# A change to a kernel

A Trainium2 kernel in raw Bass. Each change is traced through the code before it is run; then its result is given, and at the end why.

## The inputs

From the reference program:

~~~python
kernel_name = 'mk_gnn_resnorm_d4_gnn_r8_1c951b'
~~~

The reference program's inputs, by name, type and shape:

~~~text
x: float32 [12500, 32]
src: int32 [400000]
dst: int32 [400000]
edge_attr_3: float32 [400000, 3]
edge_weight: float32 [400000]
L0_gnn_W: float32 [32, 32]
L0_gnn_b: float32 [32]
L1_gnn_w: float32 [4, 32, 32]
L1_gnn_fc_w: float32 [1, 64]
L1_gnn_fc_b: float32 [1]
L1_gnn_bias: float32 [32]
L3_gnn_w1: float32 [1, 64]
L3_gnn_b1: float32 [64]
L3_gnn_w2: float32 [64, 384]
L3_gnn_b2: float32 [384]
~~~

## The kernel

This version passes the check below. Parts that the changes do not touch are left out, as marked.

~~~python
from contextlib import ExitStack, contextmanager
from math import pi, sqrt
import concourse.bass as bass
from concourse import mybir
F32 = mybir.dt.float32
I32 = mybir.dt.int32
U16 = mybir.dt.uint16
BF16 = mybir.dt.bfloat16
ALU = mybir.AluOpType
ACT = mybir.ActivationFunctionType
AX = mybir.AxisListType
P = 128
# ... lines 13 to 15 left out
HEADS = 4
# ... lines 17 to 21 left out
PER = 4
GROUP = P * PER
SLOTS = 4
# ... lines 25 to 29 left out
HALVES, PIECE, COLUMNS = PIECES["by_dst"], GROUP // PIECES["by_dst"], PER // PIECES["by_dst"]
# ... lines 31 to 34 left out
FAR = 40
SRC_AT = F + 1 + HEADS
# ... lines 37 to 39 left out
BATCH = 7
# ... lines 41 to 44 left out
CONV = MUL + 5 * BLOCK
# ... lines 46 to 56 left out
SRC_DEEP = 8
SRC_PASSES = TURNS["by_src"] * SLOTS // SRC_DEEP
class Memory:
    pass
class Steps:
# ... lines 62 to 66 left out
    def step(self, instruction):
        instruction.then_inc(self.semaphore, 1)
        self.n += 1
        return self.n
    def wait(self, n=None):
        self.engine.wait_ge(self.semaphore, self.n if n is None else n)
def spread(ap, axis, n):
    ap = ap.unsqueeze(axis)
    shape = list(ap.shape)
    shape[axis] = n
    return ap.broadcast_to(shape)
def loop(engine, first, end):
    return engine.bass.Fori(first, end, engines=[engine.engine], head_slot={engine.engine: 0})
# ... lines 80 to 89 left out
def setup(nc, k):
    with stage(nc, k) as ctx:
# ... lines 92 to 97 left out
        def _(pool):
            pool.iota(k.iota[:], pattern=[[1, P]], base=0, channel_multiplier=0,
                      allow_small_or_imprecise_dtypes=True).then_inc(made, 1)
            pool.iota(k.piece_no[:], pattern=[[1, TCOLS]], base=0, channel_multiplier=TCOLS,
                      allow_small_or_imprecise_dtypes=True).then_inc(made, 1)
            pool.memset(k.ident[:], 0.0).then_inc(cleared, 1)
# ... lines 104 to 107 left out
            pool.affine_select(out=k.ident[:], in_=k.ident[:], compare_op=ALU.not_equal, fill=1.0,
# ... lines 109 to 113 left out
        def _(dve):
            dve.memset(k.x[:, BINS - 1, :], 0.0).then_inc(padded, 1)
            dve.wait_ge(made, 6)
            dve.tensor_scalar(k.half_less[:], k.iota[:], -1.0, 0.5, ALU.mult, ALU.add).then_inc(padded, 1)
# ... lines 118 to 137 left out
def pack_edges(nc, k, q):
    CHUNKS = 5
    CHUNK = COLS // CHUNKS
    with stage(nc, k) as ctx:
# ... lines 142 to 148 left out
        sums = ctx.enter_context(nc.psum_tensor("dst_sums", [P, 2, 512], F32))
# ... lines 150 to 187 left out
        def _(pool):
# ... lines 189 to 192 left out
            pool.memset(tail[:, :, SRC_AT], -1.0).then_inc(tail_made, 1)
# ... lines 194 to 256 left out
def sort_memory(nc, ctx, name):
    def sb(n, shape, dt=F32):
        return ctx.enter_context(nc.sbuf_tensor(f"{name}_{n}", shape, dt))
    q = Memory()
    q.bins, q.mine = sb("bins", [P, COLS], BF16), sb("mine", [P, COLS], U16)
    q.signs = sb("signs", [P, BINS + 1])
    q.count, q.total, q.start, q.first = (sb(n, [P, BINS]) for n in ("count", "total", "start", "first"))
# ... lines 264 to 270 left out
def cut_bins(dve, s, k, q):
    s.step(dve.tensor_scalar(k.place_i[:], k.place_i[:], P.bit_length() - 1, None, ALU.logical_shift_right))
    s.wait()
    s.step(dve.tensor_copy(q.bins[:], k.place_i[:]))
    s.wait()
def count_bins(act, k, q, steps, first=0, end=BINS + 1):
    with loop(act, first, end) as b:
        act.sem_clear(steps)
        act.activation(q.mine[:].bitcast(BF16), q.bins[:], ACT.Sign, bias=k.half_less[:, bass.ds(b, 1)],
# ... lines 280 to 289 left out
def make_table(dve, s, k, q, sums, name):
# ... lines 291 to 298 left out
    s.step(dve.scalar_tensor_tensor(q.first[:], q.start[:], -1.0, sums[:, 1, 0:BINS], ALU.add, ALU.add))
# ... lines 300 to 314 left out
    s.step(dve.tensor_tensor(q.passed[:], spread(q.last_piece[:, 0:BINS - 1], 1, TCOLS),
                             spread(k.piece_no[:], 2, BINS - 1), ALU.is_le))
# ... lines 317 to 319 left out
    s.step(dve.tensor_tensor(q.passed[:], q.passed[:], spread(q.pieces[:, 0:BINS - 1], 1, TCOLS), ALU.mult))
# ... lines 321 to 328 left out
    s.step(dve.tensor_tensor(q.passed[:, :, 0:6], spread(q.bin_of[:], 2, 6),
                             spread(k.iota[:, PER_BANK:6 * PER_BANK + 1:PER_BANK], 1, TCOLS), ALU.is_ge))
# ... lines 331 to 346 left out
def mark_bin(dve, s, q, number):
    s.restart()
    s.step(dve.tensor_tensor(q.mine[:], q.bins[:], number.broadcast_to([P, COLS]), ALU.is_equal))
def rank_bin(dve, s, one, q, first):
    s.wait()
    s.step(dve.tensor_tensor_scan(q.running[:], one.broadcast_to([P, COLS]), q.mine[:],
                                  first, ALU.mult, ALU.add))
# ... lines 354 to 356 left out
def place_bin(dve, s, k, q, b):
    mark_bin(dve, s, q, k.iota[:, bass.ds(b, 1)])
    rank_bin(dve, s, k.ones[:, 0:1], q, q.first[:, bass.ds(b, 1)])
# ... lines 360 to 374 left out
        at = i * RUN + AT[s]
# ... lines 376 to 454 left out
def values(nc, engine, row, first, n, most):
    return nc.values_load_multi_w_load_instructions(
        row[:, bass.ds(first, n)], engines=[engine], min_val=0, max_val=most,
        skip_runtime_bounds_check_because="the table is made within these bounds")[1]
def load_pieces(nc, sp, k, i, s, rows, loaded):
    at = values(nc, mybir.EngineType.SP, k.entry["by_dst"][0:1, 0, :], (i * SLOTS + s) * HALVES, HALVES, EDGES)
# ... lines 461 to 463 left out
def bins_of(nc, engine, k, name, first, n):
    return values(nc, engine, k.entry[name][0:1, 1, :], first, n, BINS - 1)
# ... lines 466 to 484 left out
def weighted_sum(nc, k, table, q):
    width = F + 1
    with stage(nc, k) as ctx:
        def sb(n, shape, dt):
            return [ctx.enter_context(nc.sbuf_tensor(f"weighted_{n}{s}", shape, dt)) for s in range(DEEP)]
# ... lines 490 to 492 left out
        far = sb("far", [P, PER, F], F32)
# ... lines 494 to 498 left out
        extra = ctx.enter_context(nc.psum_tensor("weighted_extra", [P, 512], F32))
        iota = extra[:, 0:P]
        sums = extra[:, P:3 * P].rearrange("p (c n) -> p c n", c=2)
        rows_in = sem("rows_in")
        gathered = sem("gathered")
# ... lines 504 to 554 left out
        def _(pool):
            with loop(pool, 0, PASSES) as i:
                pool.sem_clear(begun)
                for s in range(DEEP):
                    pool.wait_ge(rows_in[s], (i + 1) * (16 * HALVES))
                    pool.sem_inc(begun, 1)
                    for j in range(PER):
                        pool.indirect_dma_start(
                            far[s][:, j, :], None, table,
                            bass.IndirectOffsetOnAxis(ap=rows[s][:, j, 0:1].bitcast(I32), axis=0)
                        ).then_inc(gathered[s], 16)
        @block.vector
        def _(dve):
            own_steps = Steps(dve, own)
            dve.memset(zeros[:], 0.0).then_inc(zeroed, 1)
            dve.tensor_copy(iota, k.iota[:]).then_inc(iota_set, 1)
# ... lines 571 to 578 left out
            def select(i, s, again):
# ... lines 580 to 582 left out
                own_steps.step(dve.tensor_tensor(
                    local.rearrange("p (h j) -> p h j", h=HALVES),
                    rows[s][:, :, 1].rearrange("p (h j) -> p h j", h=HALVES),
                    spread(first_node[:, bass.ds((i * DEEP + s) * HALVES, HALVES)], 2, COLUMNS), ALU.subtract))
# ... lines 587 to 589 left out
                dve.tensor_tensor(hot[s][:], spread(iota, 1, PER), spread(local, 2, P),
                                  ALU.is_equal).then_inc(hot_ready[s], 1)
            def one_turn(i, again, place=None):
                for s in range(DEEP):
                    select(i, s, again)
                    if place is not None:
                        at, step = place * RANKS + s // SLOTS, s % SLOTS
                        if step == 0:
                            mark_bin(dve, sort, q, iota[:, bass.ds(at, 1)])
                        elif step == 1:
                            rank_bin(dve, sort, iota[:, 1:2], q, q.first[:, bass.ds(at, 1)])
# ... lines 601 to 650 left out
        def _(act):
            def weigh(i, s, again):
                act.wait_ge(gathered[s], (i + 1) * (16 * PER))
                if again:
                    act.wait_ge(added[s], i)
                for j in range(PER):
                    last = act.activation(message[s][:, j, 0:F], far[s][:, j, :], ACT.Copy,
# ... lines 658 to 666 left out
            def count(b):
                act.sem_clear(count_steps)
                act.activation(q.mine[:].bitcast(BF16), q.bins[:], ACT.Sign, bias=k.half_less[:, bass.ds(b, 1)],
# ... lines 670 to 689 left out
def hop_sum(nc, k, table):
    name = f"hop_{k.hops}"
    k.hops += 1
    with stage(nc, k) as ctx:
        def sb(n, shape, dt):
            return [ctx.enter_context(nc.sbuf_tensor(f"{name}_{n}{s}", shape, dt)) for s in range(DEEP)]
# ... lines 696 to 698 left out
        far = sb("far", [P, PER, F], F32)
# ... lines 700 to 702 left out
        iota = ctx.enter_context(nc.psum_tensor(f"{name}_iota", [P, 512], F32))[:, 0:P]
        index_ready, gathered, hot_ready, added = (sem(n) for n in ("index_ready", "gathered", "hot_ready", "added"))
# ... lines 705 to 719 left out
        def _(pool):
            with loop(pool, 0, PASSES) as i:
                pool.sem_clear(begun)
                for s in range(DEEP):
                    pool.wait_ge(index_ready[s], i + 1)
                    pool.sem_inc(begun, 1)
                    for j in range(PER):
                        pool.indirect_dma_start(
                            far[s][:, j, :], None, table,
                            bass.IndirectOffsetOnAxis(ap=index[s][:, j:j + 1], axis=0)
                        ).then_inc(gathered[s], 16)
        @block.vector
        def _(dve):
            dve.memset(zeros[:], 0.0).then_inc(zeroed, 1)
            dve.tensor_copy(iota, k.iota[:]).then_inc(iota_set, 1)
            dve.wait_ge(iota_set, 1)
            def one_turn(i, again):
                for s in range(DEEP):
                    if again:
                        dve.wait_ge(added[s], i)
                    dve.tensor_tensor(hot[s][:], spread(iota, 1, PER), spread(k.local[:, group_columns(i, s)], 2, P),
# ... lines 741 to 748 left out
        def _(pe):
            pe.wait_ge(zeroed, 1)
            open_sums(pe, total, zeros)
            with loop(pe, 0, PASSES) as i:
                at = values(nc, mybir.EngineType.PE, k.entry["by_dst"][0:1, 1, :], i * (DEEP * HALVES),
                            DEEP * HALVES, BINS - 1)
                for s in range(DEEP):
                    pe.wait_ge(hot_ready[s], i + 1)
                    pe.wait_ge(gathered[s], (i + 1) * (16 * PER))
                    for j in range(PER):
                        last = pe.matmul(total[:].rearrange("p n c -> p (n c)")[
                                             :, bass.ds(at[s * HALVES + j // COLUMNS] * F, F)],
                                         hot[s][:, j, :], far[s][:, j, :], start=False, stop=False)
                    last.then_inc(added[s], 1)
            close_sums(pe, total, zeros, closed)
def push_rows(nc, k):
    with stage(nc, k) as ctx:
        def sb(n, shape, count, dt=F32):
            return [ctx.enter_context(nc.sbuf_tensor(f"push_{n}{s}", shape, dt)) for s in range(count)]
# ... lines 768 to 809 left out
        def _(pool):
            pool.iota(trash[:], pattern=[[GROUP, DEEP], [1, PER]], base=TRASH, channel_multiplier=PER,
                      allow_small_or_imprecise_dtypes=True).then_inc(numbered, 1)
            pool.iota(node[:], pattern=[[1, 1]], base=0, channel_multiplier=1,
# ... lines 814 to 874 left out
        def _(act):
            act.wait_ge(cleared, DEEP)
            def one_turn(i, again):
                for s in range(DEEP):
# ... lines 879 to 881 left out
                    act.copy(row[s][:, :, SRC_AT], k.source[:, group_columns(i, s)]).then_inc(row_ready[s], 1)
                    act.wait_ge(near_ready[b], nth(i, s) + 1)
                    act.copy(row[s][:, :, 0:SRC_AT], near[:, b, 0:PER * FAR].rearrange("p (j w) -> p j w", w=FAR)[
                        :, :, 0:SRC_AT]).then_inc(near_copied[b], 1)
            all_turns(act, one_turn)
def project_parts(nc, k, ctx, name, source, depth, weights, width, finish):
# ... lines 888 to 905 left out
    def tensor(pe):
        with loop(pe, 0, BINS // BATCH) as i:
            pe.wait_ge(rows_staged, i + 1)
            for b in range(BATCH):
                last = pe.transpose(turned_ps[0:depth, b * P:(b + 1) * P], staged[:, b, :], k.ident[:])
# ... lines 911 to 935 left out
def normalize_parts(nc, k, ctx, name, before=None, after=None):
# ... lines 937 to 944 left out
    def vector(dve):
# ... lines 946 to 952 left out
        s.step(dve.tensor_tensor(centred[:], k.x[:], spread(mean[:], 2, F), ALU.subtract))
# ... lines 954 to 960 left out
        s.step(dve.tensor_tensor(k.x[:], centred[:], spread(spread_of[:], 2, F), ALU.mult))
# ... lines 962 to 970 left out
def normalize(nc, k, name, before=None, after=None, store=()):
# ... lines 972 to 990 left out
def first_update_parts(nc, k, ctx):
# ... lines 992 to 994 left out
    def finish(dve, s, i, out):
        x = k.x[:, bass.ds(i * BATCH, BATCH), :]
        s.step(dve.tensor_tensor(k.update[:], out, spread(k.b0[:], 1, BATCH), ALU.add))
# ... lines 998 to 1002 left out
    def after(dve, s):
        s.step(dve.tensor_copy(k.degree[:], sums[:, :, F]))
        s.step(dve.tensor_copy(k.far_rows[:, :, 0:F], k.x[:]))
        for half in range(2):
            s.step(dve.tensor_tensor(k.scorer_parts[:], k.w1_by_f[:],
                                     spread(k.fc[:, half * F:(half + 1) * F], 1, HEADS), ALU.mult))
# ... lines 1009 to 1037 left out
def bound_parts(nc, k, ctx):
# ... lines 1039 to 1044 left out
    own, found, in_rows, reduced, shared = (k.sem(n) for n in (
        "bound_steps", "extremes_found", "extremes_in_rows", "extremes_reduced", "extremes_shared"))
    def vector(dve):
        s = Steps(dve, own)
        a_dst = k.far_rows[:, :, F + 1:F + 1 + HEADS].rearrange("p b h -> p h b")
        s.step(dve.tensor_reduce(extremes[:, 0:HEADS], a_dst, AX.X, ALU.max))
        s.step(dve.tensor_reduce(extremes[:, HEADS:], a_dst, AX.X, ALU.min))
        s.wait()
        s.step(dve.tensor_scalar(extremes[:, HEADS:], extremes[:, HEADS:], -1.0, None, ALU.mult))
        s.wait()
        dve.sem_inc(found, 1)
        dve.wait_ge(in_rows, 1)
        s.step(dve.tensor_reduce(extreme[:], turned[0:2 * HEADS, 0:P], AX.X, ALU.max))
        s.wait()
        dve.sem_inc(reduced, 1)
        dve.wait_ge(shared, 1)
        s.step(dve.tensor_copy(extremes[:], overall[:, 0:2 * HEADS]))
        s.wait()
        s.step(dve.tensor_tensor(width[:, 0:HEADS], extremes[:, 0:HEADS], extremes[:, HEADS:], ALU.add))
        s.step(dve.tensor_tensor(reach[:], k.own_score[:], spread(extremes[:, 0:HEADS], 1, BINS), ALU.add))
        s.wait()
        s.step(dve.tensor_reduce(width[:, HEADS:], width[:, 0:HEADS], AX.X, ALU.max))
        terms = k.node_terms[:].rearrange("p (b t) -> p b t", t=2 * HEADS)
        s.step(dve.tensor_copy(terms[:, :, 0:HEADS], k.own_score[:]))
        s.step(dve.scalar_tensor_tensor(terms[:, :, HEADS:], reach[:], 0.2, reach[:], ALU.mult, ALU.max))
        s.wait()
        s.step(dve.tensor_scalar(k.bounded[:], width[:, HEADS:], RANGE, None, ALU.is_le))
        s.wait()
    def tensor(pe):
        pe.wait_ge(found, 1)
        pe.transpose(turned[0:2 * HEADS, 0:P], extremes[:], k.ident[:]).then_inc(in_rows, 1)
        pe.wait_ge(reduced, 1)
        pe.matmul(overall[:, 0:2 * HEADS], extreme[:].broadcast_to([2 * HEADS, P]),
                  k.ident[0:2 * HEADS, 0:2 * HEADS], start=True, stop=True).then_inc(shared, 1)
    return vector, tensor
def attend(nc, k):
    W = F + 1
    def turn(i, slot, of):
        return i * (SRC_DEEP // of) + slot // of + 1
    with stage(nc, k) as ctx:
        def sb(n, shape, dt, count):
            return [ctx.enter_context(nc.sbuf_tensor(f"att_{n}{s}", shape, dt)) for s in range(count)]
        def sem(n, count):
            return [k.sem(f"att_{n}{s}") for s in range(count)]
        far = sb("far", [P, PER, FAR], F32, SRC_DEEP)
        masked = sb("masked", [P, PER, HEADS, P], F32, 2)
        top = sb("top", [P, 4, HEADS], F32, 2)
        node_terms = sb("node_terms", [P, 2 * HEADS], F32, 2)
        rescale = sb("rescale", [P, HEADS], F32, 2)
        scaled = ctx.enter_context(nc.sbuf_tensor("att_scaled", [P, HEADS, W], F32))
        masked_ps = ctx.enter_context(nc.psum_tensor("att_masked_ps", [P, HEADS, PER * P], F32))
        hot_ps = ctx.enter_context(nc.psum_tensor("att_hot_ps", [P, PER * P], F32))
        terms_ps = ctx.enter_context(nc.psum_tensor("att_terms_ps", [P, PER, P], F32))
        part = [ctx.enter_context(nc.psum_tensor(f"att_part{s}", [P, 512], F32)) for s in range(2)]
        gathered, far_free = sem("gathered", SRC_DEEP), sem("far_free", SRC_DEEP)
        hot_ready, absent_ready = sem("hot_ready", 2), sem("absent_ready", 2)
        masked_ready, masked_turned = sem("masked_ready", 2), sem("masked_turned", 2)
        maximum_taken = sem("maximum_taken", 1)[0]
        hot_in_psum, hot_copied = sem("hot_in_psum", 2), sem("hot_copied", 2)
        terms_ready, terms_spread = sem("terms_ready", 2), sem("terms_spread", 2)
        terms_read = sem("terms_read", 1)[0]
        score_ready, share_ready = sem("score_ready", 2), sem("share_ready", 2)
# ... lines 1107 to 1113 stand in the diff
        b_share = sb("b_share", [P, PER, HEADS], F32, SLOTS)
        b_message = sb("b_message", [P, PER, HEADS * W], F32, SLOTS)
        hot, absent = b_hot[0:2], b_hot[2:4]
        hot_turned, local, score, share, message = (
            b[0:2] for b in (b_turned, b_local, b_score, b_share, b_message))
        b_hot_ready, b_hot_in_psum, b_hot_copied = (
            sem("b_hot_ready", SLOTS), sem("b_hot_in_psum", SLOTS), sem("b_hot_copied", SLOTS))
        b_terms_spread, b_terms_read = sem("b_terms_spread", SLOTS), sem("b_terms_read", SLOTS)
        b_score_ready, b_share_ready = sem("b_score_ready", SLOTS), sem("b_share_ready", SLOTS)
        b_message_ready, b_part_ready = sem("b_message_ready", SLOTS), sem("b_part_ready", SLOTS)
        b_terms = [terms_ps, hot_ps[:].rearrange("p (j n) -> p j n", j=PER)]
        block = ctx.enter_context(nc.Block())
        entry, first_node = k.entry["by_src"], k.first_node["by_src"]
        def load_rows(sp):
            for s in range(SRC_DEEP):
                sp.sem_inc(far_free[s], 1)
            with loop(sp, 0, SRC_PASSES) as i:
                at = values(nc, mybir.EngineType.SP, entry[0:1, 0, :], i * SRC_DEEP, SRC_DEEP, EDGES)
                for s in range(SRC_DEEP):
                    sp.wait_ge(far_free[s], i + 1)
                    sp.dma_start(far[s][:], k.rows_by_src[bass.ds(at[s], GROUP), :].rearrange(
                        "(p j) w -> p j w", p=P)).then_inc(gathered[s], 16)
        def general_vector(dve):
            own_steps = Steps(dve, own)
            dve.memset(k.attention[:], 0.0).then_inc(cleared, 1)
            dve.memset(k.maximum[:], -BIG).then_inc(cleared, 1)
            dve.wait_ge(cleared, 2)
            for c in range(2):
                dve.sem_inc(part_free[c], 1)
            def select(i, s):
                c = s % 2
                own_steps.restart()
                dve.wait_ge(gathered[s], (i + 1) * 16)
                own_steps.step(dve.tensor_scalar(local[c][:], far[s][:, :, SRC_AT],
                                                 first_node[:, bass.ds(i * SRC_DEEP + s, 1)], None,
                                                 ALU.subtract))
                own_steps.wait()
                own_steps.step(dve.tensor_tensor(hot[c][:], spread(k.iota[:], 1, PER),
                                                 spread(local[c][:], 2, P), ALU.is_equal))
                own_steps.wait()
                dve.sem_inc(hot_ready[c], 1)
            def mask(i, s):
                c = s % 2
                dve.wait_ge(absent_ready[c], turn(i, s, 2))
                dve.tensor_tensor(masked[c][:], spread(absent[c][:], 2, HEADS),
                                  spread(far[s][:, :, W:W + HEADS], 3, P), ALU.add).then_inc(masked_ready[c], 1)
            def raise_maximum(i, s, at):
                c = s % 2
                own_steps.restart()
                own_score = k.own_score[:].rearrange("p b h -> p (b h)")[:, bass.ds(at * HEADS, HEADS)]
                maximum = k.maximum[:, bass.ds(at * HEADS, HEADS)]
                dve.wait_ge(masked_turned[c], turn(i, s, 2))
                own_steps.step(dve.tensor_reduce(top[c][:, 0, :], masked_ps[:], AX.X, ALU.max))
                own_steps.step(dve.tensor_copy(node_terms[c][:, 0:HEADS], own_score))
                own_steps.wait()
                dve.sem_inc(maximum_taken, 1)
                own_steps.step(dve.tensor_tensor(top[c][:, 1, :], top[c][:, 0, :], own_score, ALU.add))
                own_steps.wait()
                own_steps.step(dve.scalar_tensor_tensor(top[c][:, 2, :], top[c][:, 1, :], 0.2, top[c][:, 1, :],
                                                        ALU.mult, ALU.max))
                own_steps.wait()
                own_steps.step(dve.tensor_tensor(node_terms[c][:, HEADS:2 * HEADS], top[c][:, 2, :], maximum,
# ... lines 1176 to 1183 left out
            def edge_scores(i, s):
# ... lines 1185 to 1187 left out
                own_steps.step(dve.tensor_tensor(score[c][:, 0], terms_ps[:, :, 0:HEADS],
                                                 far[s][:, :, W:W + HEADS], ALU.add))
# ... lines 1190 to 1200 left out
            def messages(i, s):
                c = s % 2
                own_steps.restart()
                dve.wait_ge(share_ready[c], turn(i, s, 2))
                own_steps.step(dve.tensor_tensor(
                    message[c][:].rearrange("p j (h w) -> p j h w", h=HEADS),
                    spread(far[s][:, :, 0:W], 2, HEADS), spread(share[c][:], 3, W), ALU.mult))
                own_steps.wait()
                dve.sem_inc(message_ready[c], 1)
                dve.sem_inc(far_free[s], 1)
            def accumulate(i, s, at):
                c = s % 2
                own_steps.restart()
                sums = k.attention[:, bass.ds(at * (HEADS * W), HEADS * W)]
                own_steps.step(dve.tensor_tensor(scaled[:], sums.rearrange("p (h w) -> p h w", h=HEADS),
                                                 spread(rescale[c][:], 2, W), ALU.mult))
                dve.wait_ge(part_ready[c], turn(i, s, 2))
                own_steps.wait()
                own_steps.step(dve.tensor_tensor(sums, scaled[:].rearrange("p h w -> p (h w)"),
                                                 part[c][:, 0:HEADS * W], ALU.add))
                own_steps.wait()
                dve.sem_inc(part_free[c], 1)
            with loop(dve, 0, SRC_PASSES) as i:
                for s in range(0, SRC_DEEP, 2):
                    at = bins_of(nc, mybir.EngineType.DVE, k, "by_src", i * SRC_DEEP + s, 2)
# ... lines 1226 to 1233 left out
                    messages(i, s)
                    messages(i, s + 1)
                    accumulate(i, s, at[0])
                    accumulate(i, s + 1, at[1])
        def general_tensor(pe):
# ... lines 1239 to 1241 left out
            def turn_hot(i, s):
                c = s % 2
                pe.wait_ge(hot_ready[c], turn(i, s, 2))
                if s:
                    pe.wait_ge(hot_copied[(s - 1) % 2], turn(i, s - 1, 2))
                for j in range(PER):
                    last = pe.transpose(hot_ps[:, j * P:(j + 1) * P], hot[c][:, j, :], k.ident[:])
                last.then_inc(hot_in_psum[c], 1)
            def turn_masked(i, s):
                c = s % 2
                pe.wait_ge(masked_ready[c], turn(i, s, 2))
                pe.wait_ge(maximum_taken, i * SRC_DEEP + s + 1)
                for h in range(HEADS):
                    for j in range(PER):
                        last = pe.transpose(masked_ps[:, h, j * P:(j + 1) * P], masked[c][:, j, h, :],
                                            k.ident[:])
                last.then_inc(masked_turned[c], 1)
            def spread_terms(i, s):
                c = s % 2
                pe.wait_ge(terms_ready[c], turn(i, s, 2))
                pe.wait_ge(hot_copied[c], turn(i, s, 2))
                pe.wait_ge(terms_read, i * SRC_DEEP + s + 1)
                for j in range(PER):
                    last = pe.matmul(terms_ps[:, j, 0:2 * HEADS], hot_turned[c][:, j * P:(j + 1) * P],
                                     node_terms[c][:], start=True, stop=True)
                last.then_inc(terms_spread[c], 1)
            def sum_nodes(i, s):
                c = s % 2
                pe.wait_ge(message_ready[c], turn(i, s, 2))
                pe.wait_ge(part_free[c], turn(i, s, 2))
                for j in range(PER):
                    last = pe.matmul(part[c][:, 0:HEADS * W], hot[c][:, j, :], message[c][:, j, :],
                                     start=(j == 0), stop=(j == PER - 1))
                last.then_inc(part_ready[c], 1)
            with loop(pe, 0, SRC_PASSES) as i:
                for s in range(0, SRC_DEEP, 2):
                    turn_hot(i, s)
                    turn_hot(i, s + 1)
                    turn_masked(i, s)
                    turn_masked(i, s + 1)
                    spread_terms(i, s)
                    spread_terms(i, s + 1)
                    sum_nodes(i, s)
                    sum_nodes(i, s + 1)
        def general_scalar(act):
            def hide(i, s):
                c = s % 2
                act.wait_ge(hot_ready[c], turn(i, s, 2))
                act.activation(absent[c][:], hot[c][:], ACT.Copy, bias=-BIG, scale=BIG).then_inc(absent_ready[c], 1)
            def copy_hot(i, s):
                c = s % 2
                act.wait_ge(hot_in_psum[c], turn(i, s, 2))
                act.copy(hot_turned[c][:], hot_ps[:]).then_inc(hot_copied[c], 1)
            def exponents(i, s):
                c = s % 2
                act.wait_ge(terms_ready[c], turn(i, s, 2))
                act.activation(rescale[c][:], top[c][:, 3, :], ACT.Exp)
                act.wait_ge(score_ready[c], turn(i, s, 2))
                act.activation(share[c][:], score[c][:, 1], ACT.Exp).then_inc(share_ready[c], 1)
            with loop(act, 0, SRC_PASSES) as i:
                for s in range(0, SRC_DEEP, 2):
                    hide(i, s)
                    hide(i, s + 1)
                    copy_hot(i, s)
                    copy_hot(i, s + 1)
                    exponents(i, s)
                    exponents(i, s + 1)
        def bounded_vector(dve):
            steps = Steps(dve, own)
            step, wait = steps.step, steps.wait
            step(dve.memset(k.attention[:], 0.0))
            wait()
# ... lines 1314 to 1324 stand in the diff
                return step(dve.tensor_tensor(b_score[s % SLOTS][:, 0], b_terms[s % 2][:, :, 0:HEADS],
                                              far[s % SRC_DEEP][:, :, W:W + HEADS], ALU.add))
            def leaky_score(s):
                score = b_score[s % SLOTS]
                return step(dve.scalar_tensor_tensor(score[:, 1], score[:, 0], 0.2, score[:, 0], ALU.mult, ALU.max))
            def less_bound(s):
                score = b_score[s % SLOTS]
                return step(dve.tensor_tensor(score[:, 0], score[:, 1], b_terms[s % 2][:, :, HEADS:2 * HEADS],
                                              ALU.subtract))
            def cap_score(s):
                score = b_score[s % SLOTS]
                dve.tensor_scalar(score[:, 1], score[:, 0], 0.0, None, ALU.min).then_inc(b_score_ready[s % SLOTS], 1)
            def messages(i, s):
                b = s % SLOTS
                dve.wait_ge(b_share_ready[b], turn(i, s, SLOTS))
                dve.tensor_tensor(
                    b_message[b][:].rearrange("p j (h w) -> p j h w", h=HEADS),
                    spread(far[s % SRC_DEEP][:, :, 0:W], 2, HEADS), spread(b_share[b][:], 3, W),
                    ALU.mult).then_inc(b_message_ready[b], 1)
            def free_far(i, s):
                dve.wait_ge(b_message_ready[s % SLOTS], turn(i, s, SLOTS))
                dve.sem_inc(far_free[s % SRC_DEEP], 1)
            def bins(first, n):
                return bins_of(nc, mybir.EngineType.DVE, k, "by_src", first, n)
            def accumulate(i, s, at):
# ... lines 1350 to 1406 stand in the diff
            def spread_terms(i, s, at):
                b = s % SLOTS
                pe.wait_ge(b_hot_copied[b], turn(i, s, SLOTS))
                pe.wait_ge(b_terms_read[(s - 2) % SLOTS], turn(i, s, SLOTS))
                for j in range(PER):
                    last = pe.matmul(b_terms[s % 2][:, j, 0:2 * HEADS], b_turned[b][:, j * P:(j + 1) * P],
                                     k.node_terms[:, bass.ds(at * (2 * HEADS), 2 * HEADS)], start=True, stop=True)
                last.then_inc(b_terms_spread[b], 1)
            def sum_nodes(i, s):
                b = s % SLOTS
# ... lines 1417 to 1438 stand in the diff
                b = s % SLOTS
                act.wait_ge(b_hot_in_psum[b], turn(i, s, SLOTS))
                act.copy(b_turned[b][:], masked_ps[:, b, :]).then_inc(b_hot_copied[b], 1)
            def exponents(i, s):
                act.wait_ge(b_score_ready[s % SLOTS], turn(i, s, SLOTS))
                act.activation(b_share[s % SLOTS][:], b_score[s % SLOTS][:, 1],
                               ACT.Exp).then_inc(b_share_ready[s % SLOTS], 1)
            def one_turn(i, first, last):
                for s in range(SRC_DEEP):
                    copy_hot(i, s)
                    if not (first and s < 1):
                        exponents(i, s - 1)
            turns(act, SRC_PASSES, one_turn)
            exponents(SRC_PASSES - 1, SRC_DEEP - 1)
        def bounded(engine):
            return engine.value_load(k.bounded[0:1, 0:1], min_val=0, max_val=1) == 1
        @block.sync
        def _(sp):
            load_rows(sp)
        @block.vector
        def _(dve):
            with dve.If(bounded(dve)):
                bounded_vector(dve)
            with dve.Else():
                general_vector(dve)
        @block.tensor
        def _(pe):
            with pe.If(bounded(pe)):
                bounded_tensor(pe)
            with pe.Else():
                general_tensor(pe)
        @block.scalar
        def _(act):
            with act.If(bounded(act)):
                bounded_scalar(act)
            with act.Else():
                general_scalar(act)
def attention_update(nc, k):
    W = F + 1
    sums = k.attention[:].rearrange("p (b h w) -> p b h w", h=HEADS, w=W)
    def source(dve, s, i, staged):
        part = sums[:, bass.ds(i * BATCH, BATCH), :, :]
        s.step(dve.tensor_scalar(k.denominator[:], part[:, :, :, F], 1e-30, float(HEADS), ALU.max, ALU.mult))
        s.wait()
        s.step(dve.reciprocal(k.share[:], k.denominator[:]))
        s.wait()
        for h in range(HEADS):
            s.step(dve.tensor_tensor(staged[:, :, h * F:(h + 1) * F], part[:, :, h, 0:F],
                                     k.share[:, :, h:h + 1].broadcast_to([P, BATCH, F]), ALU.mult))
    def finish(dve, s, i, out):
        x = k.x[:, bass.ds(i * BATCH, BATCH), :]
        s.step(dve.tensor_tensor(k.update[:], out, spread(k.bias1[:], 1, BATCH), ALU.add))
        s.wait()
        s.step(dve.tensor_tensor(x, x, k.update[:], ALU.add))
    project(nc, k, "heads", source, HEADS * F, k.w1[:], F, finish)
    with stage(nc, k) as ctx:
        degree_ready, root_ready, inverse_ready = (k.sem(n) for n in ("degree_ready", "root_ready", "inverse_ready"))
        block = ctx.enter_context(nc.Block())
        @block.vector
        def _(dve):
            dve.tensor_scalar(k.degree[:], k.degree[:], 1.0, None, ALU.add).then_inc(degree_ready, 1)
            dve.wait_ge(root_ready, 1)
# ... lines 1501 to 1506 left out
    def after(dve, s):
        s.step(dve.scalar_tensor_tensor(k.hop_rows[:], k.x[:], 0.0, spread(k.inverse[:], 2, F),
                                        ALU.max, ALU.mult))
    normalize(nc, k, "norm1", after=after, store=[(k.hop_dram[0], k.hop_rows)])
def between_hops(nc, k):
    sums = k.sums[:].rearrange("p (b w) -> p b w", w=F + 1)[:, :, 0:F]
    with stage(nc, k) as ctx:
# ... lines 1514 to 1516 left out
        def _(dve):
            s = Steps(dve, own)
            s.step(dve.tensor_tensor(k.hop_rows[:], k.hop_rows[:], sums, ALU.add))
            for _ in range(2):
                s.wait()
                s.step(dve.tensor_tensor(k.hop_rows[:], k.hop_rows[:], spread(k.inverse[:], 2, F), ALU.mult))
# ... lines 1523 to 1531 left out
def after_hops(nc, k):
    sums = k.sums[:].rearrange("p (b w) -> p b w", w=F + 1)[:, :, 0:F]
    def before(dve, s):
        s.step(dve.tensor_tensor(k.hop_rows[:], k.hop_rows[:], sums, ALU.add))
        s.wait()
        s.step(dve.tensor_tensor(k.hop_rows[:], k.hop_rows[:], spread(k.inverse[:], 2, F), ALU.mult))
# ... lines 1538 to 1583 left out
def convolve(nc, k):
    with stage(nc, k) as ctx:
        def sb(n, shape, count):
            return [ctx.enter_context(nc.sbuf_tensor(f"conv_{n}{s}", shape, F32)) for s in range(count)]
# ... lines 1588 to 1590 left out
        far = sb("far", [P, PER, CONV], SLOTS)
# ... lines 1592 to 1605 left out
        part = [ctx.enter_context(nc.psum_tensor(f"conv_part{s}", [P, 512], F32)) for s in range(2)]
        rows_in, rows_free = sem("rows_in", SLOTS), sem("rows_free", SLOTS)
        gathered, far_free = sem("gathered", SLOTS), sem("far_free", SLOTS)
# ... lines 1609 to 1613 left out
        message_ready, part_ready, part_free = sem("message_ready", 2), sem("part_ready", 2), sem("part_free", 2)
# ... lines 1615 to 1634 left out
        def _(pool):
            for s in range(SLOTS):
                pool.sem_inc(far_free[s], 2)
            def gather(s, columns):
                for j in columns:
                    pool.indirect_dma_start(
                        far[s][:, j, :], None, k.conv_dram,
                        bass.IndirectOffsetOnAxis(ap=rows[s][:, j, 0:1].bitcast(I32), axis=0)
                    ).then_inc(gathered[s], 16)
# ... lines 1644 to 1667 left out
        def _(act):
            for c in range(2):
                act.activation(hidden[c][HIDDEN:P, :, :],
                               k.ident[HIDDEN:P, HIDDEN:HIDDEN + 1].unsqueeze(2).broadcast_to([P - HIDDEN, P, PER]),
# ... lines 1672 to 1684 left out
            def one_turn(i, first, last):
                for s in range(SLOTS):
                    c = s % 2
                    ahead = not (last and s == SLOTS - 1)
                    if ahead:
                        hide(i, s + 1, again=not (first and s == 0))
                    act.wait_ge(gathered[s], (i + 1) * (16 * PER))
                    act.wait_ge(factors_free[c], turn(i, s, 2))
                    act.copy(factors[c][:, :, 0:MUL], far[s][:, :, 0:MUL]).then_inc(copied, 1)
# ... lines 1694 to 1703 left out
                    for j in range(PER):
                        act.activation(away[:, j, :], k.iota[:], ACT.Abs,
# ... lines 1706 to 1708 left out
                    if not (first and s < 2):
# ... lines 1710 to 1719 left out
        def _(pe):
# ... lines 1721 to 1731 left out
            def sum_nodes(i, s):
                c = s % 2
                pe.wait_ge(hot_ready[c], turn(i, s, 2))
                pe.wait_ge(message_ready[c], turn(i, s, 2))
                pe.wait_ge(part_free[c], turn(i, s, 2))
                for j in range(PER):
                    h = j // COLUMNS
                    last = pe.matmul(part[c][:, h * F:(h + 1) * F], hot[c][:, j, :],
                                     message[c][:, j, 0:4, :].rearrange("p a u -> p (a u)"),
                                     start=(j % COLUMNS == 0), stop=(j % COLUMNS == COLUMNS - 1))
                last.then_inc(part_ready[c], 1)
            def one_turn(i, first, last):
                for s in range(SLOTS):
                    if not (last and s == SLOTS - 1):
                        radial(i, s + 1)
                    if not (first and s == 0):
                        sum_nodes(i, s - 1)
            radial(0, 0)
            turns(pe, TURNS["by_dst"], one_turn)
            sum_nodes(TURNS["by_dst"] - 1, SLOTS - 1)
        @block.vector
        def _(dve):
# ... lines 1754 to 1757 left out
            for c in range(2):
                dve.sem_inc(part_free[c], 1)
# ... lines 1760 to 1771 left out
            def direction(s, at):
                return spread(rows[s % SLOTS][:, :, 3 + at:6 + at], 3, MUL)
            def blocks(s, at):
                return far[s][:, :, MUL + at * BLOCK:MUL + (at + 3) * BLOCK].rearrange("p j (o m) -> p j o m", m=BLOCK)
# ... lines 1776 to 1780 left out
            def along_r(s):
                return step(dve.tensor_tensor(vector_out(s), direction(s, 0),
                                              spread(message[s % 2][:, :, 4, :], 2, 3), ALU.mult))
# ... lines 1784 to 1786 left out
            def accumulate(i, s, h, at):
                c = s % 2
                dve.wait_ge(part_ready[c], turn(i, s, 2))
                sums = k.sums[:, bass.ds(at * (F + 1), F)]
                return step(dve.tensor_tensor(sums, sums, part[c][:, h * F:(h + 1) * F], ALU.add))
            def one_group(i, s, before, added):
                c = s % 2
                p = s - 1
                dve.wait_ge(gathered[s], (i + 1) * (16 * PER))
# ... lines 1796 to 1800 left out
                if added:
                    bins = bins_of(nc, mybir.EngineType.DVE, k, "by_dst", (i * SLOTS + s - 2) * HALVES, HALVES)
# ... lines 1803 to 1816 left out
                n_products = step(dve.tensor_tensor(
                    products_a[:], radial_a[:, c].rearrange("p j (q m) -> p j q m", m=2 * MUL),
                    spread(factors[c][:], 2, 2 * MUL), ALU.mult))
                def product_b(o):
                    return dve.tensor_tensor(
                        products_b[:, o], radial_b[:, c].rearrange("p j (u m) -> p j u m", m=BLOCK),
                        spread(blocks(s, 0)[:, :, o, :], 2, MUL), ALU.mult)
# ... lines 1824 to 1832 left out
                if added:
                    n_added = accumulate(i, s - 2, 0, bins[0])
                step(product_b(1))
                if added:
                    for h in range(1, HALVES):
                        wait(n_added)
                        n_added = accumulate(i, s - 2, h, bins[h])
                product_b(2).then_inc(radial_free[c], 1)
                if added:
                    wait(n_added)
                    dve.sem_inc(part_free[c], 1)
            def one_turn(i, first, last):
                steps.restart()
                for s in range(SLOTS):
                    one_group(i, s, before=not (first and s == 0), added=not (first and s < 2))
# ... lines 1848 to 1855 left out
            for n in (s - 1, s):
                bins = bins_of(nc, mybir.EngineType.DVE, k, "by_dst", (i * SLOTS + n) * HALVES, HALVES)
                for h in range(HALVES):
                    accumulate(i, n, h, bins[h])
# ... lines 1860 to 1869 left out
def gnn_kernel(nc, x, src, dst, edge_attr_3, edge_weight, L0_gnn_W, L0_gnn_b, L1_gnn_w, L1_gnn_fc_w,
# ... lines 1871 to 1890 left out
    with ExitStack() as ctx:
        def sb(name, shape, dt=F32):
            return ctx.enter_context(nc.sbuf_tensor(name, shape, dt))
        k.iota, k.ident, k.before, k.ones = (sb(n, [P, P]) for n in ("iota", "ident", "before", "ones"))
# ... lines 1895 to 1964 left out
~~~

## The check

Each version is built for the chip and then run in the instruction-level simulator with its race detector on. The run must end, and the outputs must be finite and agree with the reference within bounds. A version can fail by a data race, a semaphore race, a deadlock, NaN or inf, wrong values, a read of memory that it has not written, or a refusal by the build. The simulator fills memory that was never written with NaN and refuses most reads of bytes that still belong to an earlier tile.

## Change 1, to the kernel above

~~~diff
--- before.py
+++ after.py
@@ -1107,7 +1107,7 @@
         message_ready, part_ready, part_free = sem("message_ready", 2), sem("part_ready", 2), sem("part_free", 2)
         own = sem("vector_steps", 1)[0]
         cleared = sem("cleared", 1)[0]
-        b_hot = sb("b_hot", [P, PER, P], F32, SLOTS)
+        b_hot = sb("b_hot", [P, PER, P], F32, SLOTS) + [masked[0][:, q] for q in range(SLOTS)]
         b_local = sb("b_local", [P, PER], F32, SLOTS)
         b_turned = sb("b_turned", [P, PER * P], F32, SLOTS)
         b_score = sb("b_score", [P, 2, PER, HEADS], F32, SLOTS)
@@ -1314,11 +1314,11 @@
             for c in range(2):
                 dve.sem_inc(part_free[c], 1)
             def local_node(i, s):
-                dve.wait_ge(gathered[s], (i + 1) * 16)
-                return step(dve.tensor_scalar(b_local[s % SLOTS][:], far[s][:, :, SRC_AT],
+                dve.wait_ge(gathered[s % SRC_DEEP], (i + s // SRC_DEEP + 1) * 16)
+                return step(dve.tensor_scalar(b_local[s % SLOTS][:], far[s % SRC_DEEP][:, :, SRC_AT],
                                               first_node[:, bass.ds(i * SRC_DEEP + s, 1)], None, ALU.subtract))
             def one_hot(s):
-                dve.tensor_tensor(b_hot[s % SLOTS][:], spread(k.iota[:], 1, PER),
+                dve.tensor_tensor(b_hot[s % SRC_DEEP][:], spread(k.iota[:], 1, PER),
                                   spread(b_local[s % SLOTS][:], 2, P), ALU.is_equal).then_inc(b_hot_ready[s % SLOTS], 1)
             def raw_score(i, s):
                 dve.wait_ge(b_terms_spread[s % SLOTS], turn(i, s, SLOTS))
@@ -1350,57 +1350,69 @@
                 dve.wait_ge(b_part_ready[s % SLOTS], turn(i, s, SLOTS))
                 sums = k.attention[:, bass.ds(at * (HEADS * W), HEADS * W)]
                 return step(dve.tensor_tensor(sums, sums, part[s % 2][:, 0:HEADS * W], ALU.add))
-            def one_group(i, s, groups, at):
-                if groups > 2:
+            def one_group(i, s, first, last, at, n_local):
+                if not (last and s == SRC_DEEP - 1):
+                    if n_local:
+                        wait(n_local)
+                    one_hot(s + 1)
+                n_local = None
+                if not (last and s >= SRC_DEEP - 2):
+                    n_local = local_node(i, s + 2)
+                if not (first and s < 2):
                     messages(i, s - 2)
-                n_local = local_node(i, s)
-                if groups > 2:
+                scored = not (first and s < 1)
+                if scored:
+                    n_raw = raw_score(i, s - 1)
+                if not (first and s < 2):
                     free_far(i, s - 2)
-                if groups > 1:
-                    n_raw = raw_score(i, s - 1)
-                wait(n_local)
-                one_hot(s)
-                if groups > 1:
+                if scored:
                     wait(n_raw)
                     n_leaky = leaky_score(s - 1)
-                if groups > 1:
+                if at is not None:
+                    n_added = accumulate(i, s - 4, at)
+                if scored:
                     wait(n_leaky)
                     n_less = less_bound(s - 1)
-                if groups > 3:
-                    n_added = accumulate(i, s - 3, at)
-                if groups > 1:
                     wait(n_less)
                     dve.sem_inc(b_terms_read[(s - 1) % SLOTS], 1)
                     cap_score(s - 1)
-                if groups > 3:
+                if at is not None:
                     wait(n_added)
-                    dve.sem_inc(part_free[(s - 3) % 2], 1)
+                    dve.sem_inc(part_free[s % 2], 1)
+                return n_local
             def one_turn(i, first, last):
                 steps.restart()
-                at = [None, None, None, *bins(0, SRC_DEEP - 3)] if first else bins(i * SRC_DEEP - 3, SRC_DEEP)
+                at = [None] * 4 + [*bins(0, SRC_DEEP - 4)] if first else bins(i * SRC_DEEP - 4, SRC_DEEP)
+                n_local = None
                 for s in range(SRC_DEEP):
-                    one_group(i, s, groups=min(s + 1, SLOTS) if first else SLOTS, at=at[s])
+                    n_local = one_group(i, s, first, last, at[s], n_local)
                 wait()
+            local_node(0, 0)
+            wait()
+            one_hot(0)
+            local_node(0, 1)
+            wait()
             turns(dve, SRC_PASSES, one_turn)
             steps.restart()
             i, s = SRC_PASSES - 1, SRC_DEEP - 1
+            messages(i, s - 1)
             wait(raw_score(i, s))
             wait(leaky_score(s))
             wait(less_bound(s))
             dve.sem_inc(b_terms_read[s % SLOTS], 1)
             cap_score(s)
-            at = bins(i * SRC_DEEP + SRC_DEEP - 3, 3)
-            for s in range(SRC_DEEP - 3, SRC_DEEP):
-                if s > SRC_DEEP - 3:
+            at = bins(i * SRC_DEEP + SRC_DEEP - 4, 4)
+            for n in range(4):
+                wait(accumulate(i, s - 3 + n, at[n]))
+                dve.sem_inc(part_free[n % 2], 1)
+                if n == 0:
                     messages(i, s)
-                wait(accumulate(i, s, at[s - (SRC_DEEP - 3)]))
-                dve.sem_inc(part_free[s % 2], 1)
         def bounded_tensor(pe):
             def turn_hot(i, s):
                 b = s % SLOTS
                 pe.wait_ge(b_hot_ready[b], turn(i, s, SLOTS))
                 for j in range(PER):
-                    last = pe.transpose(masked_ps[:, b, j * P:(j + 1) * P], b_hot[b][:, j, :], k.ident[:])
+                    last = pe.transpose(masked_ps[:, b, j * P:(j + 1) * P], b_hot[s % SRC_DEEP][:, j, :], k.ident[:])
                 last.then_inc(b_hot_in_psum[b], 1)
             def bins(first, n):
                 return bins_of(nc, mybir.EngineType.PE, k, "by_src", first, n)
@@ -1417,22 +1429,22 @@
                 pe.wait_ge(b_message_ready[b], turn(i, s, SLOTS))
                 pe.wait_ge(part_free[s % 2], turn(i, s, 2))
                 for j in range(PER):
-                    last = pe.matmul(part[s % 2][:, 0:HEADS * W], b_hot[b][:, j, :], b_message[b][:, j, :],
+                    last = pe.matmul(part[s % 2][:, 0:HEADS * W], b_hot[s % SRC_DEEP][:, j, :], b_message[b][:, j, :],
                                      start=(j == 0), stop=(j == PER - 1))
                 last.then_inc(b_part_ready[b], 1)
             def one_turn(i, first, last):
                 at = [None, *bins(0, SRC_DEEP - 1)] if first else bins(i * SRC_DEEP - 1, SRC_DEEP)
                 for s in range(SRC_DEEP):
+                    turn_hot(i, s)
                     if not (first and s < 1):
                         spread_terms(i, s - 1, at[s])
-                    turn_hot(i, s)
-                    if not (first and s < 2):
-                        sum_nodes(i, s - 2)
+                    if not (first and s < 3):
+                        sum_nodes(i, s - 3)
             for s in range(SLOTS // 2, SLOTS):
                 pe.sem_inc(b_terms_read[s], 1)
             turns(pe, SRC_PASSES, one_turn)
             spread_terms(SRC_PASSES - 1, SRC_DEEP - 1, bins(SRC_PASSES * SRC_DEEP - 1, 1)[0])
-            for s in range(SRC_DEEP - 2, SRC_DEEP):
+            for s in range(SRC_DEEP - 3, SRC_DEEP):
                 sum_nodes(SRC_PASSES - 1, s)
         def bounded_scalar(act):
             def copy_hot(i, s):
~~~

### Trace

1. The hunks, in order.
 - `b_hot` grows from 4 entries to 8; entries 4..7 are views `masked[0][:, q]`.
 - `local_node` and `one_hot` take group numbers up to 9: `far`, `gathered` and `b_hot` go modulo 8, `b_local` and `b_hot_ready` modulo 4.
 - `one_group` on Vector is reordered. One-hot runs one group ahead, local two ahead, messages two behind, scores one behind, accumulate four behind. A prologue and a new tail are added.
 - `turn_hot` and `sum_nodes` index `b_hot` modulo 8. The PE turn becomes turn_hot(s), spread_terms(s-1), sum_nodes(s-3), and its tail sums three groups.

2. Are the new operands legal? `masked` has shape `[P, PER, HEADS, P]`, so `masked[0][:, q]` is [128, 4, 128] F32 in SBUF. That is the shape of a `b_hot` entry, because PER and HEADS are both 4. `b_hot[..][:]` and `[:, j, :]` slice it as they slice the tensor. `sb` returns a list, so `+` joins lists, and `hot, absent = b_hot[0:2], b_hot[2:4]` still name real tensors. `mask` writes `masked[0]` only in `general_vector`, on the other side of `dve.If(bounded(dve))`. No SBUF is added.

3. Is every one-hot fed by a finished local value? The prologue makes local 0, waits, makes one_hot 0 and local 1, and waits. Turn 0, group 0 has `n_local = None` and issues one_hot(1), whose local is already waited for. It then issues local 2. Group 1 does `wait(n_local)` before one_hot(2). Group 6 makes local 8 and group 7 waits for it before one_hot(8). Group 7 makes local 9, covered by the `wait()` closing the turn, so the next turn's group 0 may skip it. In the last turn group 5 makes local 7, group 6 issues one_hot(7) and makes none, and group 7 does neither.

4. Are indices and counts right past 7? For s = 9, `gathered[1]` is awaited at `(i + 2) * 16`, the next pass's load. `first_node` column i·8+9 is column 1 of the next pass, skipped in the last turn. For `one_hot(8)`, entry 0 and `b_hot_ready[0]` are used; PE waits `turn(i+1, 0, 4)` = 2i+3, and two one-hots per slot per turn plus the prologue's give that value. With s-3 = -3, slot 1 and turn(i,-3,4) = 2i fit group 8i-3; part_free turn(i,-3,2) = 4i-1 is that group's place among the odd ones.

5. Can one_hot(s+1) overwrite a matrix still being read? Its slot last held group s-7. PE reads that in turn_hot(s-7) and sum_nodes(s-7). Vector waits `b_part_ready` for s-7 in accumulate during group s-3, well before group s. At first reuse, one_hot(8) in group 7 follows accumulate(0) in group 4. With four slots, group s-3 would be overwritten early; eight slots leave room.

6. Is `b_local` safe with only four entries? local_node(s+2) replaces local s-2, read by one_hot(s-2) in group s-3. Group s-1 ran raw_score(s-2), which waited `b_terms_spread`; that follows `b_hot_copied`, `b_hot_in_psum` and `b_hot_ready` of s-2. The reader had completed. For s = 2 the chain runs through raw_score(0) in group 1.

7. Other four-deep buffers.
 - `b_message`: messages(s-2) replaces s-6, whose accumulate was in group s-2. In the tail, messages(7) replaces group 3, accumulated in group 7 of the loop.
 - `b_share`: exponents(s) replaces s-4. It follows cap_score(s) in group s+1, and `free_far` in group s-2 waited for messages(s-4) to finish.
 - `b_score`: raw_score(s-1) replaces s-5; messages(s-5) in group s-3 waited for ACT's exponent, which reads that score.
 - `b_turned`: copy_hot(s) follows turn_hot(s), which PE issues after spread_terms(s-4). The TensorE page of the Trainium skill states that matmuls start and complete in program order, so that read is over.

8. PSUM. `masked_ps[:, b, :]` is one 2 KiB bank per slot. turn_hot(s) now precedes spread_terms(s-1), but its bank was last read by copy_hot(s-4), awaited through `b_hot_copied` in spread_terms(s-4), at PE step s-3. `b_terms` has two banks: spread_terms(g) waits `b_terms_read` of g-2, raised after raw_score and less_bound have both been waited for. `part[s % 2]` is guarded by `part_free`: accumulate(s-4) frees parity s % 2, and group s-4 has that parity. The PSUM page of the Trainium skill wants guarding by bank × quadrant; these waits cover whole banks.

9. Does `far` get reloaded too soon, or too late? Group s-2 is read by its local, its raw_score in group s-1 (followed by `wait(n_raw)`), and messages in group s. `free_far` waits `b_message_ready` before raising `far_free`. The prefetch of s+2 in group s needs slot s-6, freed in group s-4, so SP can load it.

10. Deadlock, middle trip s = 4. Vector issues one_hot(5), local 6, messages(2). The last needs exponents(2), ACT step 3, fed by cap_score(2) in group 3. raw_score(3) needs PE step 4 as far as spread_terms(3): turn_hot(4) needs one_hot(4) from group 3, and `b_terms_read` of group 1 was raised in group 2. PE step 3 ended with sum_nodes(0), needing messages(0) from group 2 and the initial `part_free`. accumulate(0) then needs exactly that sum. ACT step 4 copies hot 4 and then waits cap_score(3), at the end of group 4. PE ends with sum_nodes(1), needing messages(1) from group 3. All requirements point backwards.

11. The tail. Vector runs messages(6), whose exponent ACT issued in step 7, then raw_score(7), which needs spread_terms(7) from the PE tail. That comes after sum_nodes(4), needing messages(4) and the free from accumulate(2), both in group 6. accumulate(4) follows; messages(7) uses exponents(7) after cap_score(7). Accumulates 5, 6 and 7 need sums 5, 6 and 7, which PE issues. Their `part_free` comes from accumulates 3, 4 and 5, freed in group 7 and at n = 0 and 1. Group parity 4+n equals `n % 2`. The `bins` call starts at i·8+4, matching groups 4..7.

12. Is the same-engine chain complete? leaky waits for raw, less waits for leaky, cap waits for less. accumulate now lies between leaky and less; `wait(n_added)` precedes the free and the next read-modify-write, so repeated bins add correctly. The count is cumulative on one strict-FIFO engine, so a wait for an earlier number is met by that many completions. The prologue and every turn end with `wait()`, so a clear in `steps.restart()` finds no pending increment; the body of restart is left out.

13. Are bins aligned? The first turn gives None for groups 0..3, then bins 0..3. Later turns start at i·8-4, which is group s-4 for s = 0. Each of `b_hot_ready`, `b_message_ready` and `part_free` gets its next increment only after the previous wait on it has been passed, by steps 5, 7 and 8. The peeling of first and last turns by `turns` is left out, but `convolve` relies on the same flags.

14. No fault remains. The riskiest access is one_hot(s+1) writing a slot PE may still use for sum_nodes(s-7); the `b_part_ready` wait in accumulate at group s-3 closes it. The forecast is a pass, with the remaining doubt on the left-out helpers.

Verdict before the run: it passes the check (chance of passing: 90 in 100).

### Result

The version passed the check. It also gave the right result on a Trainium2 chip.

## Why change 1 passed

A near version was refused by the build:

~~~text
AssertionError: ran out of SBUF while allocating tensor att_b_message0 (dt.float32[128, 4, 132]); need 2112B, have 1984B (base=227360, top=229344)
  line 1974, in kernel: gnn_kernel(nc, *args)
  line 1949, in gnn_kernel: attend(nc, k)
  line 1115, in attend: b_message = sb("b_message", [P, PER, HEADS * W], F32, SLOTS)
  line 1086, in sb: return [ctx.enter_context(nc.sbuf_tensor(f"att_{n}{s}", shape, dt)) for s in range(count)]
~~~

From that version to this one:

~~~diff
--- before.py
+++ after.py
@@ -1108,5 +1108,5 @@
         own = sem("vector_steps", 1)[0]
         cleared = sem("cleared", 1)[0]
-        b_hot = sb("b_hot", [P, PER, P], F32, SRC_DEEP)
+        b_hot = sb("b_hot", [P, PER, P], F32, SLOTS) + [masked[0][:, q] for q in range(SLOTS)]
         b_local = sb("b_local", [P, PER], F32, SLOTS)
         b_turned = sb("b_turned", [P, PER * P], F32, SLOTS)
@@ -1383,5 +1383,5 @@
             def one_turn(i, first, last):
                 steps.restart()
-                at = [None] * 4 + bins(0, SRC_DEEP - 4) if first else bins(i * SRC_DEEP - 4, SRC_DEEP)
+                at = [None] * 4 + [*bins(0, SRC_DEEP - 4)] if first else bins(i * SRC_DEEP - 4, SRC_DEEP)
                 n_local = None
                 for s in range(SRC_DEEP):
~~~

The schedule now holds one-hot matrices for eight groups. `one_hot(s + 1)` in group s reuses the entry of group s-7, whose last reader, `sum_nodes`, is proved finished by the `b_part_ready` wait in `accumulate` during group s-3. Four entries would have replaced group s-3, which PE sums only in its step s.

The depth had to cost no SBUF. The line that keeps it right is `b_hot = sb("b_hot", [P, PER, P], F32, SLOTS) + [masked[0][:, q] for q in range(SLOTS)]`. `masked[0]` takes 4·4·128·4 = 8192 bytes per partition, exactly four matrices of 2048. Only the general branch uses it, so the bounded branch can borrow it.

The near version allocated `SRC_DEEP` matrices instead, 8192 bytes more. Its message shows the shortage at `att_b_message0`: 2112 bytes needed, 1984 left. All four `b_message` tensors need 8448. Adding 8192 back to 1984 gives 10176, enough with 1728 left. The rule is SBUF capacity, from the message; that the branches exclude each other comes from `dve.If(bounded(dve))` and `dve.Else()` in the code. The near version's other difference, `[*bins(...)]`, plays no part in this message, and its effect alone was not run.

The trace in hindsight. The forecast was right. Step 2 decided the point the near version fails on: the views have the right shape, are otherwise unused in the bounded branch, and add no SBUF. Step 5 closes the reuse of the matrices.

Step 13 is wrong in its support: "by steps 5, 7 and 8". Step 5 treats group s-7, while the earlier waiter on `b_hot_ready` is `turn_hot` of s-3. The chain in step 6 covers that: `raw_score(s-2)` in group s-1 already follows `turn_hot(s-2)`. The conclusion stands.

Step 10 names "the initial `part_free`" for `sum_nodes(0)`, which holds only in the first turn. In a later turn that increment comes from the accumulate of group -2, made in group 2, so the requirement still points backwards.

Steps 12 and 13 lean on the left-out bodies of `restart` and `turns`; the pass shows no fault there in this run. Step 14's riskiest access is sound, but the near version failed over space.

To carry over, when a deeper pipeline needs more buffers in a nearly full SBUF, add up the new bytes, and if they are borrowed from another tensor, check that its size and shape fit and that its own users lie only in the branch not taken, or that waits order them against the new users.
